# A change to a kernel

A Trainium2 kernel in raw Bass. Each change is traced through the code before it is run; then its result is given, and at the end why.

## The kernel

This version passes the check below. Lines that stand in the diff are not repeated here, as marked.

~~~python
from contextlib import ExitStack
import concourse.bass as bass
from concourse import mybir
F32 = mybir.dt.float32
F32R = mybir.dt.float32r
I32 = mybir.dt.int32
# ... lines 7 to 41 stand in the diff
    GROUPS = NF // FEATS
    RING = 6
    SPLIT = 3
    QUARTERS = 4
    SLOTS = P // QUARTERS
    ROWS_Q = P // QUARTERS
    NB = 2
    BATCH_G = ROWS_Q // NB
    WRAP = DELTAS
    WIDE = NF + WRAP
# ... lines 52 to 61 stand in the diff
        def pb(name, shape):
            return ctx.enter_context(nc.psum_tensor(name, shape, F32))
        def sem(name):
            return ctx.enter_context(nc.semaphore(name))
        w1_high = sb("w1_high", [P, CHUNKS, HID1], F32R)
        w1_low = sb("w1_low", [P, CHUNKS, HID1], F32R)
        w2_high = sb("w2_high", [P, C1, HID2], F32R)
        w2_low = sb("w2_low", [P, C1, HID2], F32R)
        b1_sb = sb("b1_sb", [P, C1])
        b2_rows = sb("b2_rows", [P, HID2])
        w3_rows = sb("w3_rows", [P, HID2])
        identity = sb("identity", [P, P])
        w_stage = sb("w_stage", [P, STAGES, HID1])
        idx = sb("idx", [P, TILES, NF], I32)
        gathered = sb("gathered", [P, RING, FEATS, D])
        emb = [sb(f"emb_{k}", [P, P, NF]) for k in range(2)]
# ... lines 78 to 85 stand in the diff
        hid1 = sb("hid1", [P, HID1])
        hid1_t = hid1[:].rearrange("p (c b) -> p c b", c=C1)
        hid1_high = sb("hid1_high", [P, C1, P], F32R)
        hid1_low = sb("hid1_low", [P, C1, P], F32R)
        hid1_high_f32 = hid1_high[:].bitcast(F32)
        hid2 = sb("hid2", [P, HID2])
# ... lines 92 to 130 stand in the diff
        bias2_done = sem("bias2_done")
        y_ready = sem("y_ready")
# ... lines 133 to 161 stand in the diff
            def load_weight(n):
                kind, c, rows = STAGED[n]
                wait(sp, w_low_done, n - STAGES + 1)
                slot = n % STAGES
                if kind == "w1" and c < NF:
                    src, dst = w_dense[c * P:(c + 1) * P, :], w_stage[:, slot, :]
                elif kind == "w1":
                    src = w_pairs[pair_base[c - NF]:pair_base[c - NF] + rows, :]
                    dst = w_stage[0:rows, slot, :]
                else:
# ... lines 172 to 192 stand in the diff
            sp.dma_start(idx[:, 0:1, :], ids_t[:, 0:1, :]).then_inc(ids_loaded[0], 16)
            sp.dma_start(identity[:], eye).then_inc(identity_loaded, 16)
# ... lines 195 to 223 stand in the diff
            pool.wait_ge(ids_loaded[0], 16)
            for t in range(TILES):
                if t == 1:
                    pool.wait_ge(ids_loaded[1], 16)
                for g in range(GROUPS):
                    slot = ring_slot(t, g)
                    wait(pool, group_transposed, t * GROUPS + g - RING + 1)
                    for k in range(FEATS):
                        f = g * FEATS + k
                        pool.indirect_dma_start(
# ... lines 234 to 244 stand in the diff
                kind, c, rows = STAGED[n]
                slot = n % STAGES
                act.wait_ge(w_loaded[slot], (n // STAGES + 1) * 16)
                if kind == "w1":
                    dst, src = w1_high[0:rows, c, :], w_stage[0:rows, slot, :]
                else:
                    dst = w2_high[:, c:c + 2, :].rearrange("p c n -> p (c n)")
                    src = w_stage[:, slot, :]
                nc.scalar.activation(dst, src, ACT.Copy).then_inc(w_high_done, 1)
# ... lines 254 to 267 stand in the diff
                        weight_high(n)
                act.wait_ge(group_transposed, t * GROUPS + g + 1)
                if t == LAST and g == GROUPS - 1:
                    copy_whole(t, g)
                    copy_high(t, g)
# ... lines 273 to 291 stand in the diff
                    nc.scalar.activation(hid1_t[:, c, :], p_hid1_t[:, c, :], ACT.Relu,
                                         bias=b1_sb[:, c:c + 1]).then_inc(hid1_relu_done, 1)
# ... lines 294 to 334 stand in the diff
            def weight_low(n):
                kind, c, rows = STAGED[n]
                slot = n % STAGES
                dve.wait_ge(w_high_done, n + 1)
                if kind == "w1":
                    dst, src = w1_low[0:rows, c, :], w_stage[0:rows, slot, :]
                    high = w1_high[:].bitcast(F32)[0:rows, c, :]
                else:
                    dst = w2_low[:, c:c + 2, :].rearrange("p c n -> p (c n)")
                    src = w_stage[:, slot, :]
                    high = w2_high[:].bitcast(F32)[:, c:c + 2, :].rearrange("p c n -> p (c n)")
                nc.vector.tensor_tensor(dst, src, high, ALU.subtract).then_inc(w_low_done, 1)
            def group_low(t, g):
                s = t * GROUPS + g
                if t == 0:
                    for n in range(FEATS * g, FEATS * (g + 1)):
# ... lines 351 to 369 stand in the diff
                nc.vector.tensor_copy(hid1[:], p_hid1[t % 2][:]).then_inc(hid1_copied, 1)
# ... lines 371 to 382 stand in the diff
                half = HID1 // 2
                for h in range(2):
                    nc.vector.tensor_copy(hid1[:, h * half:(h + 1) * half],
                                          p_hid1[t % 2][:, h * half:(h + 1) * half]).then_inc(hid1_copied, 1)
            def last_hid1_split(t):
                dve.wait_ge(hid2_done, t)
                for c in range(C1):
                    dve.wait_ge(hid1_relu_done, t * C1 + c + 1)
                    nc.vector.tensor_copy(hid1_high[:, c, :], hid1_t[:, c, :]).then_inc(hid1_high_done, 1)
                    dve.wait_ge(hid1_high_done, t + 1 + c)
                    nc.vector.tensor_tensor(hid1_low[:, c, :], hid1_t[:, c, :], hid1_high_f32[:, c, :],
                                            ALU.subtract).then_inc(hid1_low_done, 1)
            def layer3(t):
                dve.wait_ge(hid2_done, t + 1)
                wait(dve, y_ready, t)
                nc.vector.tensor_tensor(hid2[:], p_hid2[:, 0:HID2], b2_rows[:], ALU.add).then_inc(bias2_done, 1)
                dve.wait_ge(bias2_done, t + 1)
                wait(dve, y_stored, (t - 1) * 16)
# ... lines 401 to 449 stand in the diff
            def three_passes(dst, high, low, w_high, w_low, start, stop):
                nc.tensor.matmul(dst, high, w_high, start=start, stop=False)
                nc.tensor.matmul(dst, high, w_low, start=False, stop=False)
                return nc.tensor.matmul(dst, low, w_high, start=False, stop=stop)
            def layer1_group(t, g, par, first=False):
                s = t * GROUPS + g
                if g == 0:
                    wait(pe, hid1_copied, t - 1)
                pe.wait_ge(group_low_done, s + 1)
                for k in range(FEATS):
                    f = g * FEATS + k
                    if first:
                        pe.wait_ge(w_low_done, f + 1)
                    last = three_passes(p_hid1[par][:], emb_high[:, g % SPLIT, k, :], emb_low[:, g % SPLIT, k, :],
# ... lines 464 to 476 stand in the diff
                wait(pe, hid1_relu_done, t * C1)
                for c in range(C1):
                    last = nc.tensor.transpose(p_hid1_t[:, c, :], hid1[:, c * P:(c + 1) * P], identity[:])
                last.then_inc(hid1_transposed, 1)
            def last_transpose_hid1(t):
                for half in range(2):
                    pe.wait_ge(hid1_copied, t + 1 + half)
                    for c in range(half * C1 // 2, (half + 1) * C1 // 2):
                        last = nc.tensor.transpose(last_hid1_t[half][:, c, :], hid1[:, c * P:(c + 1) * P],
                                                   identity[:])
                    last.then_inc(hid1_transposed, 1)
            def layer2(t, by_chunk=False):
                wait(pe, bias2_done, t)
                for c in range(C1):
                    if by_chunk or c == 0:
                        pe.wait_ge(hid1_low_done, t + 1 + c)
                    last = three_passes(p_hid2[:, 0:HID2], hid1_high[:, c, :], hid1_low[:, c, :],
                                        w2_high[:, c, :], w2_low[:, c, :], c == 0, c == C1 - 1)
                last.then_inc(hid2_done, 1)
            def pair_products(t, par, calls):
# ... lines 497 to 551 stand in the diff
                layer2(t, by_chunk=True)
            pe.wait_ge(identity_loaded, 16)
            pe.wait_ge(zeroed, 1)
# ... lines 555 to 561 stand in the diff
                    tile(2 * i + 2 + k, k)
            tile(LAST - 1, 0)
            last_tile(LAST, 1)
N_TABLES = 27
def kernel(**inputs):
    import numpy as np
    import concourse.bacc as bacc
    from concourse.bass_utils import run_bass_kernel_spmd
# ... lines 570 to 582 stand in the diff
        "w3": np.asarray(inputs["W_top3"]).reshape(-1),
        "eye": np.eye(P, dtype=np.float32),
    }
    for f in range(N_TABLES):
        arrays[f"tbl_{f}"] = np.asarray(inputs[f"tbl_{f}"])
    arrays = {k + "_dram": np.ascontiguousarray(v) for k, v in arrays.items()}
# ... lines 589 to 595 stand in the diff
~~~

## The check

Each version is built for the chip and then run in the instruction-level simulator with its race detector on. The run must end, and the outputs must be finite and agree with the reference within bounds. A version can fail by a data race, a semaphore race, a deadlock, NaN or inf, wrong values, a read of memory that it has not written, or a refusal by the build. The simulator fills memory that was never written with NaN and refuses most reads of bytes that still belong to an earlier tile.

## Change 1, to the kernel above

~~~diff
--- before.py
+++ after.py
@@ -7,35 +7,33 @@
 ACT = mybir.ActivationFunctionType
 ALU = mybir.AluOpType
 P = 128
-def pair_layout(features, ctx_rows):
+def pair_layout(features):
     deltas = (features - 1) // 2
     per_chunk = features // 3
     first_pair = features * P
     first_ctx = first_pair + features * (features - 1) // 2
-    room = P - per_chunk * deltas
-    ctx_in_chunk = [min(room, ctx_rows), ctx_rows - min(room, ctx_rows), 0]
-    rows, taken = [], 0
+    rows = []
     for c in range(3):
-        rows.append([first_ctx + taken + k for k in range(ctx_in_chunk[c])])
-        taken += ctx_in_chunk[c]
         for i in range(c * per_chunk, (c + 1) * per_chunk):
             for delta in range(1, deltas + 1):
                 a, b = sorted((i, (i + delta) % features))
-                rows[c].append(first_pair + a * features - a * (a + 1) // 2 + b - a - 1)
-    return rows, ctx_in_chunk
-def dlrm_tower(nc, ids, tables, ctx_t, w_dense, w_pairs, b1_t, w2, b2, w3, eye, out):
+                rows.append(first_pair + a * features - a * (a + 1) // 2 + b - a - 1)
+            rows.append(first_ctx + i)
+    return rows
+def dlrm_tower(nc, ids, tables, ctx_rows, w_dense, w_pairs, b1_t, w2, b2, w3, eye, out):
     B, NF = ids.shape
     D = tables[0].shape[1]
     HID1 = w_dense.shape[1]
     HID2 = w2.shape[1]
     TILES = B // P
-    CTX = ctx_t.shape[0]
+    CTX = ctx_rows.shape[1]
     assert D == P and B % P == 0 and TILES % 2 == 0 and TILES >= 6 and NF == 27
     assert HID1 == 512 and HID2 <= 512 and HID1 % P == 0
-    pair_rows, ctx_in_chunk = pair_layout(NF, CTX)
     DELTAS = (NF - 1) // 2
     ROWS_I = NF // 3
-    K_PAIR = [len(r) for r in pair_rows]
+    assert CTX == NF
+    ROW = DELTAS + 1
+    K_PAIR = ROWS_I * ROW
     CHUNKS = NF + 3
     C1 = HID1 // P
     FEATS = 3
@@ -52,10 +50,11 @@
     STAGES = 6
     CALLS = 8
     PER_CALL = ROWS_Q // CALLS
+    SEQUENCE = [0, 1, 2, 3, 4, 5, "pairs", 6, 7, 8]
+    STEPS = len(SEQUENCE)
     ids_t = ids.rearrange("(t p) f -> p t f", p=P)
+    ctx_t = ctx_rows.rearrange("(t p) n -> p t n", p=P)
     out_t = out.rearrange("(t p) o -> t p o", p=P)
-    pairs_d = nc.dram_tensor("pairs_dram", [QUARTERS, SLOTS, WIDE, ROWS_Q], F32, kind="Internal")
-    pairs_rows = pairs_d.ap().rearrange("s r c g -> (s r) c g")
     with ExitStack() as ctx:
         def sb(name, shape, dt=F32):
             return ctx.enter_context(nc.sbuf_tensor(name, shape, dt))
@@ -78,8 +77,9 @@
         emb_high = sb("emb_high", [P, SPLIT, FEATS, P], F32R)
         emb_low = sb("emb_low", [P, SPLIT, FEATS, P], F32R)
         emb_high_f32 = emb_high[:].bitcast(F32)
-        prod = sb("prod", [P, NF, ROWS_Q])
-        inter = sb("inter", [P, 3, P])
+        ctx_sb = sb("ctx_sb", [P, TILES, CTX])
+        products = sb("products", [P, WIDE, ROWS_Q])
+        pairs = sb("pairs", [P, NF, ROW])
         inter_high = sb("inter_high", [P, 3, P], F32R)
         inter_low = sb("inter_low", [P, 3, P], F32R)
         inter_high_f32 = inter_high[:].bitcast(F32)
@@ -92,39 +92,34 @@
         y = sb("y", [P, 2, 1])
         p_hid1 = [pb(f"p_hid1_{k}", [P, HID1]) for k in range(2)]
         p_group = [pb(f"p_group_{k}", [P, 4, P]) for k in range(2)]
-        p_prod = [pb(f"p_prod_{k}", [P, 512]) for k in range(2)]
+        p_prod = pb("p_prod", [P, NB, 512])
         p_hid1_t = pb("p_hid1_t", [P, C1, P])
         p_hid2 = pb("p_hid2", [P, 512])
-        last_hid1_t = [p_hid1_t, p_group[0]]
+        last_hid1_t = [p_hid1_t, p_group[1]]
         identity_loaded = sem("identity_loaded")
         consts_loaded = sem("consts_loaded")
         w_loaded = [sem(f"w_loaded_{k}") for k in range(STAGES)]
         ids_loaded = [sem(f"ids_loaded_{k}") for k in range(2)]
         group_gathered = [sem(f"group_gathered_{k}") for k in range(RING)]
-        prod_stored = sem("prod_stored")
-        wrap_stored = sem("wrap_stored")
-        ctx_loaded = sem("ctx_loaded")
-        pairs_loaded = sem("pairs_loaded")
-        last_chunk_loaded = [sem(f"last_chunk_{c}_loaded") for c in range(3)]
-        last_quarter_loaded = sem("last_quarter_loaded")
         y_stored = sem("y_stored")
         group_transposed = sem("group_transposed")
         group_used = sem("group_used")
-        prod_bank_done = sem("prod_bank_done")
+        products_done = sem("products_done")
+        pairs_transposed = sem("pairs_transposed")
         hid1_done = sem("hid1_done")
         hid1_transposed = sem("hid1_transposed")
         hid2_done = sem("hid2_done")
         w_high_done = sem("w_high_done")
         group_high_done = sem("group_high_done")
         group_copied = sem("group_copied")
-        prod_copied_act = sem("prod_copied_act")
         inter_high_done = sem("inter_high_done")
         hid1_relu_done = sem("hid1_relu_done")
         hid1_high_done = sem("hid1_high_done")
         zeroed = sem("zeroed")
         w_low_done = sem("w_low_done")
         group_low_done = sem("group_low_done")
-        prod_copied_dve = sem("prod_copied_dve")
+        rows_done = sem("rows_done")
+        pairs_placed = sem("pairs_placed")
         inter_low_done = sem("inter_low_done")
         hid1_copied = sem("hid1_copied")
         hid1_low_done = sem("hid1_low_done")
@@ -133,29 +128,23 @@
         def wait(eng, s, value):
             if not isinstance(value, int) or value > 0:
                 eng.wait_ge(s, value)
-        W1_CHUNKS = [("w1", c, P if c < NF else K_PAIR[c - NF]) for c in range(CHUNKS)]
+        W1_CHUNKS = [("w1", c, P if c < NF else K_PAIR) for c in range(CHUNKS)]
         W2_PAIRS = [("w2", c, P) for c in range(0, C1, 2)]
         STAGED = W1_CHUNKS + W2_PAIRS
-        pair_base = [sum(K_PAIR[:c]) for c in range(3)]
-        CTX_DMAS = sum(1 for n in ctx_in_chunk if n)
-        PAIR_DMAS = 3 * QUARTERS
-        LAST_ORDER = (1, 0, 2)
+        pair_base = [c * K_PAIR for c in range(3)]
         LAST = TILES - 1
-        CONSTS = 3
+        CONSTS = 4
         def ring_slot(t, g):
             return (t * GROUPS + g) % RING
-        def bank_of(t, g):
-            return p_group[(t * GROUPS + g) % 2][:, 0:FEATS, :]
-        def product_copy(b):
-            src = p_prod[b][:, 0:BATCH_G * NF].rearrange("p (g c) -> p g c", c=NF)
-            return prod[:, :, b * BATCH_G:(b + 1) * BATCH_G].rearrange("p c g -> p g c"), src
-        def load_pairs(eng, c, loaded, quarters=range(QUARTERS)):
-            for s in quarters:
-                lo, i0 = ctx_in_chunk[c], c * ROWS_I
-                src = bass.AP(pairs_d, ((s * SLOTS + i0) * WIDE + i0 + 1) * ROWS_Q,
-                              [[(WIDE + 1) * ROWS_Q, ROWS_I], [ROWS_Q, DELTAS], [1, ROWS_Q]])
-                eng.dma_start(inter[lo:lo + ROWS_I * DELTAS, c, s * ROWS_Q:(s + 1) * ROWS_Q],
-                              src).then_inc(loaded, 16)
+        def bank_of(g):
+            return p_group[SEQUENCE.index(g) % 2][:, 0:FEATS, :]
+        pairs_bank = p_group[SEQUENCE.index("pairs") % 2][:, 0:3, :]
+        last_pairs_bank = p_group[0][:, 0:3, :]
+        def steps(first_tile=0):
+            return [(t, n) for t in range(first_tile, TILES) for n in SEQUENCE if t or n != "pairs"]
+        def chunk_columns(c):
+            return pairs[:, c * ROWS_I:(c + 1) * ROWS_I, :].rearrange("p i n -> p (i n)")
+        diagonals = bass.AP(products, ROWS_Q, [[WIDE * ROWS_Q, P], [ROWS_Q + 1, NF], [ROWS_Q, DELTAS]])
         block = ctx.enter_context(nc.Block())
         @block.sync
         def _(sp):
@@ -172,21 +161,6 @@
                     src = w2.rearrange("(c p) n -> p c n", p=P)[:, c:c + 2, :]
                     dst = w_stage[:, slot, :].rearrange("p (c n) -> p c n", c=2)
                 sp.dma_start(dst, src).then_inc(w_loaded[slot], 16)
-            def load_ctx(t):
-                wait(sp, inter_low_done, t)
-                k = 0
-                for c in range(3):
-                    n = ctx_in_chunk[c]
-                    if n:
-                        sp.dma_start(inter[0:n, c, :],
-                                     ctx_t[k:k + n, t * P:(t + 1) * P]).then_inc(ctx_loaded, 16)
-                        k += n
-            def store_products(t):
-                sp.wait_ge(prod_copied_act, t + 1)
-                sp.wait_ge(prod_copied_dve, t + 1)
-                wait(sp, pairs_loaded, t * (PAIR_DMAS * 16))
-                sp.dma_start(pairs_rows[:, 0:NF, :], prod[:]).then_inc(prod_stored, 16)
-                sp.dma_start(pairs_rows[:, NF:WIDE, :], prod[:, 0:WRAP, :]).then_inc(wrap_stored, 16)
             def store_y(t):
                 sp.wait_ge(y_ready, t + 1)
                 sp.dma_start(out_t[t], y[:, t % 2, :]).then_inc(y_stored, 16)
@@ -195,29 +169,14 @@
             for n in range(STAGES):
                 load_weight(n)
             sp.dma_start(idx[:, 1:TILES, :], ids_t[:, 1:TILES, :]).then_inc(ids_loaded[1], 16)
+            sp.dma_start(ctx_sb[:], ctx_t).then_inc(consts_loaded, 16)
             sp.dma_start(b1_sb[:], b1_t).then_inc(consts_loaded, 16)
             sp.dma_start(b2_rows[:], b2.partition_broadcast(P)).then_inc(consts_loaded, 16)
             sp.dma_start(w3_rows[:], w3.partition_broadcast(P)).then_inc(consts_loaded, 16)
             for n in range(STAGES, len(STAGED)):
                 load_weight(n)
-            sp.wait_ge(zeroed, 1)
-            for t in range(LAST):
-                load_ctx(t)
-                store_products(t)
-                sp.wait_ge(prod_stored, (t + 1) * 16)
-                sp.wait_ge(wrap_stored, (t + 1) * 16)
-                for c in range(3):
-                    load_pairs(sp, c, pairs_loaded)
-                if t > 0:
-                    store_y(t - 1)
-            load_ctx(LAST)
-            store_products(LAST)
-            sp.wait_ge(prod_stored, TILES * 16)
-            sp.wait_ge(wrap_stored, TILES * 16)
-            load_pairs(sp, 1, last_chunk_loaded[1])
-            load_pairs(sp, 2, last_chunk_loaded[2], range(QUARTERS - 1))
-            store_y(LAST - 1)
-            store_y(LAST)
+            for t in range(TILES):
+                store_y(t)
             sp.wait_ge(y_stored, TILES * 16)
         @block.gpsimd
         def _(pool):
@@ -234,11 +193,6 @@
                             gathered[:, slot, k, :], None, tables[f],
                             bass.IndirectOffsetOnAxis(ap=idx[:, t, f:f + 1], axis=0),
                         ).then_inc(group_gathered[slot], 16)
-            pool.wait_ge(inter_low_done, LAST)
-            pool.wait_ge(prod_stored, TILES * 16)
-            load_pairs(pool, 0, last_chunk_loaded[0])
-            pool.wait_ge(wrap_stored, TILES * 16)
-            load_pairs(pool, 2, last_quarter_loaded, [QUARTERS - 1])
         @block.scalar
         def _(act):
             def weight_high(n):
@@ -254,14 +208,14 @@
             def copy_high(t, g):
                 s = t * GROUPS + g
                 wait(act, group_used, s - SPLIT + 1)
-                nc.scalar.activation(emb_high[:, s % SPLIT, :, :], bank_of(t, g),
+                nc.scalar.activation(emb_high[:, s % SPLIT, :, :], bank_of(g),
                                      ACT.Copy).then_inc(group_high_done, 1)
             def copy_whole(t, g):
                 if g == 0:
-                    wait(act, prod_bank_done, (t - 1) * NB)
+                    wait(act, products_done, t - 1)
                 f0 = g * FEATS
                 nc.scalar.activation(emb[t % 2][:, :, f0:f0 + FEATS].rearrange("p b f -> p f b"),
-                                     bank_of(t, g), ACT.Copy).then_inc(group_copied, 1)
+                                     bank_of(g), ACT.Copy).then_inc(group_copied, 1)
             def group_copies(t, g):
                 if t == 0:
                     for n in range(FEATS * g, FEATS * (g + 1)):
@@ -273,19 +227,16 @@
                 else:
                     copy_high(t, g)
                     copy_whole(t, g)
-                if t == 0 and g == GROUPS - 1:
-                    for n in range(NF, len(STAGED)):
-                        weight_high(n)
-            def copy_products(t):
-                act.wait_ge(prod_bank_done, t * NB + 1)
-                wait(act, prod_stored, t * 16)
-                wait(act, wrap_stored, t * 16)
-                nc.scalar.activation(*product_copy(0), ACT.Copy).then_inc(prod_copied_act, 1)
-            def inter_to_high(t):
-                act.wait_ge(pairs_loaded, (t + 1) * (PAIR_DMAS * 16))
-                act.wait_ge(ctx_loaded, (t + 1) * (CTX_DMAS * 16))
+            def pairs_high(t):
+                act.wait_ge(pairs_transposed, t + 1)
                 wait(act, hid1_done, t)
-                nc.scalar.activation(inter_high[:], inter[:], ACT.Copy).then_inc(inter_high_done, 1)
+                nc.scalar.activation(inter_high[:], pairs_bank, ACT.Copy).then_inc(inter_high_done, 1)
+            def last_pairs_high(t):
+                act.wait_ge(hid1_done, t)
+                for c in range(3):
+                    act.wait_ge(pairs_transposed, t + 1 + c)
+                    nc.scalar.activation(inter_high[0:K_PAIR, c, :], last_pairs_bank[0:K_PAIR, c, :],
+                                         ACT.Copy).then_inc(inter_high_done, 1)
             def relu1(t):
                 act.wait_ge(hid1_transposed, t + 1)
                 for c in range(C1):
@@ -294,41 +245,30 @@
                 act.wait_ge(hid1_relu_done, (t + 1) * C1)
                 wait(act, hid2_done, t)
                 nc.scalar.activation(hid1_high[:], hid1_t, ACT.Copy).then_inc(hid1_high_done, 1)
-            def last_inter_to_high(t):
-                act.wait_ge(ctx_loaded, (t + 1) * (CTX_DMAS * 16))
-                act.wait_ge(hid1_done, t)
-                for c in LAST_ORDER:
-                    by_gpsimd = 1 if c == 2 else 0
-                    act.wait_ge(last_chunk_loaded[c], (QUARTERS - by_gpsimd) * 16)
-                    if by_gpsimd:
-                        act.wait_ge(last_quarter_loaded, 16)
-                    nc.scalar.activation(inter_high[:, c, :], inter[:, c, :], ACT.Copy).then_inc(inter_high_done, 1)
             def last_relu1(t):
                 for c in range(C1):
                     half = c // (C1 // 2)
                     act.wait_ge(hid1_transposed, t + 1 + half)
                     nc.scalar.activation(hid1_t[:, c, :], last_hid1_t[half][:, c, :], ACT.Relu,
                                          bias=b1_sb[:, c:c + 1]).then_inc(hid1_relu_done, 1)
-            act.wait_ge(zeroed, 1)
+            order = steps()
             group_copies(0, 0)
             group_copies(0, 1)
-            for t in range(TILES):
-                for g in range(GROUPS):
-                    ahead = t * GROUPS + g + 2
-                    if ahead < TILES * GROUPS:
-                        group_copies(ahead // GROUPS, ahead % GROUPS)
-                    if g == 0 and t == 0:
-                        act.wait_ge(consts_loaded, CONSTS * 16)
-                    if g == 0 and t >= 2:
-                        relu1(t - 2)
-                    if g == 1 and t >= 1:
-                        copy_products(t - 1)
-                    if g == GROUPS - 2 and 1 <= t < LAST:
-                        inter_to_high(t - 1)
-            inter_to_high(LAST - 1)
-            copy_products(LAST)
+            for k, (t, n) in enumerate(order):
+                if k + 2 < len(order):
+                    ahead_t, ahead = order[k + 2]
+                    if ahead == "pairs":
+                        pairs_high(ahead_t - 1)
+                    else:
+                        group_copies(ahead_t, ahead)
+                if n == 0 and t == 0:
+                    act.wait_ge(consts_loaded, CONSTS * 16)
+                if n == 0 and t >= 2:
+                    relu1(t - 2)
+                if t == 1 and n != "pairs" and NF + n < len(STAGED):
+                    weight_high(NF + n)
             relu1(LAST - 1)
-            last_inter_to_high(LAST)
+            last_pairs_high(LAST)
             last_relu1(LAST)
         @block.vector
         def _(dve):
@@ -351,19 +291,29 @@
                         weight_low(n)
                 dve.wait_ge(group_high_done, s + 1)
                 dve.wait_ge(group_copied, s + 1)
-                nc.vector.tensor_tensor(emb_low[:, s % SPLIT, :, :], bank_of(t, g),
+                nc.vector.tensor_tensor(emb_low[:, s % SPLIT, :, :], bank_of(g),
                                         emb_high_f32[:, s % SPLIT, :, :], ALU.subtract).then_inc(group_low_done, 1)
-                if t == 0 and g == GROUPS - 1:
-                    for n in range(NF, len(STAGED)):
-                        weight_low(n)
-            def copy_products(t):
-                dve.wait_ge(prod_bank_done, t * NB + 2)
-                wait(dve, prod_stored, t * 16)
-                wait(dve, wrap_stored, t * 16)
-                nc.vector.tensor_copy(*product_copy(1)).then_inc(prod_copied_dve, 1)
-            def inter_to_low(t):
+            def products_to_rows(t):
+                by_feature = p_prod[:, :, 0:BATCH_G * NF].rearrange("p b (g c) -> p c b g", c=NF)
+                rows = products[:].rearrange("p c (b g) -> p c b g", b=NB)
+                dve.wait_ge(products_done, t + 1)
+                wait(dve, pairs_placed, 2 * t)
+                nc.vector.transpose(rows[:, 0:NF], by_feature).then_inc(rows_done, 1)
+                nc.vector.transpose(rows[:, NF:WIDE], by_feature[:, 0:WRAP]).then_inc(rows_done, 1)
+                dve.wait_ge(rows_done, 2 * (t + 1))
+                wait(dve, pairs_transposed, t)
+                nc.vector.tensor_copy(pairs[:, :, 0:DELTAS], diagonals).then_inc(pairs_placed, 1)
+                nc.vector.tensor_copy(pairs[:, :, DELTAS], ctx_sb[:, t, :]).then_inc(pairs_placed, 1)
+            def pairs_low(t):
                 dve.wait_ge(inter_high_done, t + 1)
-                nc.vector.tensor_tensor(inter_low[:], inter[:], inter_high_f32, ALU.subtract).then_inc(inter_low_done, 1)
+                nc.vector.tensor_tensor(inter_low[:], pairs_bank, inter_high_f32,
+                                        ALU.subtract).then_inc(inter_low_done, 1)
+            def last_pairs_low(t):
+                for c in range(3):
+                    k = K_PAIR
+                    dve.wait_ge(inter_high_done, t + 1 + c)
+                    nc.vector.tensor_tensor(inter_low[0:k, c, :], last_pairs_bank[0:k, c, :],
+                                            inter_high_f32[0:k, c, :], ALU.subtract).then_inc(inter_low_done, 1)
             def copy_hid1(t):
                 dve.wait_ge(hid1_done, t + 1)
                 wait(dve, hid1_low_done, t)
@@ -371,12 +321,6 @@
             def hid1_to_low(t):
                 dve.wait_ge(hid1_high_done, t + 1)
                 nc.vector.tensor_tensor(hid1_low[:], hid1_t, hid1_high_f32, ALU.subtract).then_inc(hid1_low_done, 1)
-            def last_inter_to_low(t, arrivals):
-                for n in arrivals:
-                    c = LAST_ORDER[n]
-                    dve.wait_ge(inter_high_done, t + 1 + n)
-                    nc.vector.tensor_tensor(inter_low[:, c, :], inter[:, c, :], inter_high_f32[:, c, :],
-                                            ALU.subtract).then_inc(inter_low_done, 1)
             def last_copy_hid1(t):
                 dve.wait_ge(hid1_done, t + 1)
                 dve.wait_ge(hid1_low_done, t)
@@ -401,49 +345,65 @@
                 nc.vector.scalar_tensor_tensor(out=hid2[:], in0=hid2[:], scalar=0.0, in1=w3_rows[:],
                                                op0=ALU.max, op1=ALU.mult,
                                                accum_out=y[:, t % 2, :]).then_inc(y_ready, 1)
-            for bank in p_prod:
-                nc.vector.memset(bank[:], 0.0)
-            nc.vector.memset(inter[:], 0.0).then_inc(zeroed, 1)
-            dve.wait_ge(zeroed, 1)
+            nc.vector.memset(p_prod[:], 0.0).then_inc(zeroed, 1)
+            order = steps()
             group_low(0, 0)
             group_low(0, 1)
-            for t in range(TILES):
-                for g in range(GROUPS):
-                    ahead = t * GROUPS + g + 2
-                    if ahead < TILES * GROUPS:
-                        group_low(ahead // GROUPS, ahead % GROUPS)
-                    if g == 0 and t == 0:
-                        dve.wait_ge(consts_loaded, CONSTS * 16)
-                    if g == 1 and t >= 2:
-                        hid1_to_low(t - 2)
-                    if g == 2 and t >= 1:
-                        copy_products(t - 1)
-                    if g == 4 and t >= 2:
-                        layer3(t - 2)
-                    if g == GROUPS - 2 and 1 <= t < LAST:
-                        inter_to_low(t - 1)
-                        copy_hid1(t - 1)
-            inter_to_low(LAST - 1)
-            copy_products(LAST)
+            for k, (t, n) in enumerate(order):
+                if k + 2 < len(order):
+                    ahead_t, ahead = order[k + 2]
+                    if ahead == "pairs":
+                        pairs_low(ahead_t - 1)
+                    else:
+                        group_low(ahead_t, ahead)
+                if n == 0 and t == 0:
+                    dve.wait_ge(consts_loaded, CONSTS * 16)
+                if t == 1 and n != "pairs" and NF + n < len(STAGED):
+                    weight_low(NF + n)
+                if n == 1 and t >= 2:
+                    hid1_to_low(t - 2)
+                if n == 2 and t >= 1:
+                    products_to_rows(t - 1)
+                if n == 4 and t >= 2:
+                    layer3(t - 2)
+                if n == 6 and 1 <= t < LAST:
+                    copy_hid1(t - 1)
+            products_to_rows(LAST)
             copy_hid1(LAST - 1)
             hid1_to_low(LAST - 1)
-            last_inter_to_low(LAST, [0])
+            last_pairs_low(LAST)
             layer3(LAST - 1)
-            last_inter_to_low(LAST, [1, 2])
             last_copy_hid1(LAST)
             last_hid1_split(LAST)
             layer3(LAST)
         @block.tensor
         def _(pe):
             def transpose_group(t, g, par):
-                s = t * GROUPS + g
+                at = SEQUENCE.index(g)
                 slot = ring_slot(par, g)
                 pe.wait_ge(group_gathered[slot], (landings(t, g, par)) * (FEATS * 16))
-                wait(pe, group_low_done, s - 1)
+                if at >= 2 and SEQUENCE[at - 2] == "pairs" and not (isinstance(t, int) and t == 0):
+                    pe.wait_ge(inter_low_done, t)
+                elif at < 2:
+                    wait(pe, group_low_done, t * GROUPS + g - 1)
+                else:
+                    before = [n for n in SEQUENCE[:at - 1] if n != "pairs"][-1]
+                    pe.wait_ge(group_low_done, t * GROUPS + before + 1)
                 for k in range(FEATS):
-                    last = nc.tensor.transpose(p_group[(par * GROUPS + g) % 2][:, k, :], gathered[:, slot, k, :],
-                                               identity[:])
+                    last = nc.tensor.transpose(bank_of(g)[:, k, :], gathered[:, slot, k, :], identity[:])
                 last.then_inc(group_transposed, 1)
+            def transpose_pairs(t):
+                before = SEQUENCE[SEQUENCE.index("pairs") - 2]
+                pe.wait_ge(pairs_placed, 2 * (t + 1))
+                pe.wait_ge(group_low_done, (t + 1) * GROUPS + before + 1)
+                for c in range(3):
+                    last = nc.tensor.transpose(pairs_bank[0:K_PAIR, c, :], chunk_columns(c), identity[:])
+                last.then_inc(pairs_transposed, 1)
+            def last_transpose_pairs(t):
+                pe.wait_ge(pairs_placed, 2 * (t + 1))
+                for c in range(3):
+                    nc.tensor.transpose(last_pairs_bank[0:K_PAIR, c, :], chunk_columns(c),
+                                        identity[:]).then_inc(pairs_transposed, 1)
             def landings(t, g, par):
                 first = (par * GROUPS + g) // RING + 1
                 return first + (t - par) * GROUPS // RING if isinstance(t, int) else first + (t - par) // 2 * 3
@@ -464,13 +424,13 @@
                                         w1_high[:, f, :], w1_low[:, f, :], f == 0, False)
                 last.then_inc(group_used, 1)
             def layer1_pairs(t, par, by_chunk=False):
-                for n, c in enumerate(LAST_ORDER if by_chunk else range(3)):
-                    if by_chunk or n == 0:
-                        pe.wait_ge(inter_low_done, t + 1 + n)
-                    k = K_PAIR[c]
+                for c in range(3):
+                    if by_chunk or c == 0:
+                        pe.wait_ge(inter_low_done, t + 1 + c)
+                    k = K_PAIR
                     last = three_passes(p_hid1[par][:], inter_high[0:k, c, :], inter_low[0:k, c, :],
                                         w1_high[0:k, NF + c, :], w1_low[0:k, NF + c, :], False,
-                                        n == 2)
+                                        c == 2)
                 last.then_inc(hid1_done, 1)
             def transpose_hid1(t):
                 pe.wait_ge(hid1_copied, t + 1)
@@ -497,55 +457,64 @@
                 for n in calls:
                     if n == 0:
                         pe.wait_ge(group_copied, (t + 1) * GROUPS)
-                        wait(pe, prod_copied_act, t)
-                    if n == CALLS // NB:
-                        wait(pe, prod_copied_dve, t)
+                        wait(pe, rows_done, 2 * t)
                     b, k0 = n // (CALLS // NB), n % (CALLS // NB) * PER_CALL
                     for k in range(k0, k0 + PER_CALL):
                         for s in range(QUARTERS):
                             x = emb[par][:, s * ROWS_Q + b * BATCH_G + k, :]
-                            last = nc.tensor.matmul(p_prod[b][s * SLOTS:s * SLOTS + NF, k * NF:(k + 1) * NF],
+                            last = nc.tensor.matmul(p_prod[s * SLOTS:s * SLOTS + NF, b, k * NF:(k + 1) * NF],
                                                     x, x, start=True, stop=True)
-                    if n % (CALLS // NB) == CALLS // NB - 1:
-                        last.then_inc(prod_bank_done, 1)
+                    if n == CALLS - 1:
+                        last.then_inc(products_done, 1)
             def tile(t, par, depth=2):
                 other = (par + 1) % 2
-                for g in range(GROUPS):
-                    if g < GROUPS - 2:
-                        transpose_group(t, g + 2, par)
+                order = [n for n in SEQUENCE if depth or n != "pairs"]
+                for at, n in enumerate(order):
+                    if at + 2 >= len(order):
+                        transpose_group(t + 1, at + 2 - len(order), other)
+                    elif order[at + 2] == "pairs":
+                        transpose_pairs(t - 1)
                     else:
-                        transpose_group(t + 1, g + 2 - GROUPS, other)
-                    layer1_group(t, g, par, depth == 0)
-                    if g == 0 and depth >= 1:
+                        transpose_group(t, order[at + 2], par)
+                    if n == "pairs":
+                        if depth == 1:
+                            pe.wait_ge(w_low_done, len(STAGED))
+                        layer1_pairs(t - 1, other)
+                    else:
+                        layer1_group(t, n, par, depth == 0)
+                    if n == 0 and depth >= 1:
                         pair_products(t - 1, other, [3, 4, 5])
-                    if g == 1 and depth >= 1:
+                    if n == 1 and depth >= 1:
                         pair_products(t - 1, other, [6, 7])
-                    if g == 2 and depth >= 2:
+                    if n == 2 and depth >= 2:
                         layer2(t - 2)
-                    if g == GROUPS - 2 and depth >= 1:
-                        layer1_pairs(t - 1, other)
-                    if g == GROUPS - 1:
+                    if n == GROUPS - 1:
                         pair_products(t, par, [0, 1, 2])
                         if depth >= 1:
                             transpose_hid1(t - 1)
             def last_tile(t, par):
                 other = (par + 1) % 2
-                for g in range(GROUPS - 1):
-                    if g < GROUPS - 3:
-                        transpose_group(t, g + 2, par)
-                    layer1_group(t, g, par)
-                    if g == 0:
+                for at, n in enumerate(SEQUENCE[:-1]):
+                    ahead = SEQUENCE[at + 2] if at + 2 < STEPS - 1 else None
+                    if ahead == "pairs":
+                        transpose_pairs(t - 1)
+                    elif ahead is not None:
+                        transpose_group(t, ahead, par)
+                    if n == "pairs":
+                        layer1_pairs(t - 1, other)
+                    else:
+                        layer1_group(t, n, par)
+                    if n == 0:
                         pair_products(t - 1, other, [3, 4, 5])
-                    if g == 1:
+                    if n == 1:
                         pair_products(t - 1, other, [6, 7])
-                    if g == 2:
+                    if n == 2:
                         layer2(t - 2)
-                    if g == GROUPS - 3:
-                        transpose_group(t, GROUPS - 1, par)
+                transpose_group(t, GROUPS - 1, par)
                 pair_products(t, par, range(CALLS))
-                layer1_pairs(t - 1, other)
                 layer1_group(t, GROUPS - 1, par)
                 transpose_hid1(t - 1)
+                last_transpose_pairs(t)
                 layer2(t - 1)
                 layer1_pairs(t, par, by_chunk=True)
                 last_transpose_hid1(t)
@@ -555,7 +524,6 @@
             transpose_group(0, 0, 0)
             transpose_group(0, 1, 0)
             tile(0, 0, depth=0)
-            pe.wait_ge(w_low_done, len(STAGED))
             tile(1, 1, depth=1)
             with pe.Fori(0, TILES // 2 - 2) as i:
                 for k in range(2):
@@ -570,13 +538,14 @@
     nc = bacc.Bacc("TRN2", target_bir_lowering=False, num_devices=1)
     w1 = np.asarray(inputs["W_top1"])
     dense_ctx = np.asarray(inputs["dense_ctx"])
-    pair_rows, _ = pair_layout(N_TABLES, dense_ctx.shape[1])
-    pair_rows = np.array([r for chunk in pair_rows for r in chunk])
+    pair_rows = pair_layout(N_TABLES)
+    padding = N_TABLES - dense_ctx.shape[1]
+    w_padded = np.concatenate([w1, np.zeros((padding, w1.shape[1]), w1.dtype)])
     arrays = {
         "ids": np.asarray(inputs["ids"]),
-        "ctx_t": np.ascontiguousarray(dense_ctx.T),
+        "ctx_rows": np.pad(dense_ctx, ((0, 0), (0, padding))),
         "w_dense": np.ascontiguousarray(w1[:N_TABLES * P]),
-        "w_pairs": np.ascontiguousarray(w1[pair_rows]),
+        "w_pairs": np.ascontiguousarray(w_padded[np.array(pair_rows)]),
         "b1_t": np.ascontiguousarray(np.asarray(inputs["b_top1"]).reshape(-1, P).T),
         "w2": np.asarray(inputs["W_top2"]),
         "b2": np.asarray(inputs["b_top2"]),
@@ -589,7 +558,7 @@
     aps = {k[:-5]: nc.dram_tensor(k, v.shape, mybir.dt.from_np(v.dtype), kind="ExternalInput").ap()
            for k, v in arrays.items()}
     out = nc.dram_tensor("out_dram", (dense_ctx.shape[0], 1), F32, kind="ExternalOutput").ap()
-    dlrm_tower(nc, aps["ids"], [aps[f"tbl_{f}"] for f in range(N_TABLES)], aps["ctx_t"], aps["w_dense"],
+    dlrm_tower(nc, aps["ids"], [aps[f"tbl_{f}"] for f in range(N_TABLES)], aps["ctx_rows"], aps["w_dense"],
                aps["w_pairs"], aps["b1_t"], aps["w2"], aps["b2"], aps["w3"], aps["eye"], out)
     r = run_bass_kernel_spmd(nc, [arrays], core_ids=[0])
     return r.results[0]["out_dram"]
~~~

### Trace

1. The diff in order, without judgement.
- Layout: each pair chunk becomes 9 features × (13 pairs + 1 context row). `ROW` = 14 and `K_PAIR` = 126.
- `SEQUENCE`: a "pairs" step is put between groups 5 and 6. The DRAM scratch `pairs_d` goes.
- SBUF: `prod` and `inter` go. `ctx_sb`, `products` [P, 40, 32] and `pairs` [P, 27, 14] come.
- PSUM: `p_prod` becomes one two-bank tensor. Pairs are transposed into `p_group[0]`, and `last_hid1_t[1]` moves to `p_group[1]`.
- Semaphores: the store and load semaphores go. `products_done`, `pairs_transposed`, `rows_done` and `pairs_placed` come, and `CONSTS` is 4.
- SP and Pool lose the scratch DMAs. SP's context loads, one set per tile before, become one load into `ctx_sb`.
- ACT and DVE: new loops over `steps()`, `pairs_high`/`pairs_low`, `products_to_rows` and the `last_` forms. Weights 27..31 are split in tile 1.
- PE: `transpose_pairs`, `last_transpose_pairs`, new waits and new step order.
- Host: padded context and reordered `w_pairs`.

2. Layout. The weight rows per feature are 13 pairs and then `first_ctx + i`. `pairs[:, :, 0:DELTAS]` and `pairs[:, :, DELTAS]` use the same order. A chunk is 9 × 14 = 126 columns, and `pair_base` is c·126 of 378 rows. Context is padded to 27 columns, and W1 gets the same number of zero rows. These agree.

3. `products_to_rows`. `by_feature` is [128, 27, 2, 16] with c step 1, b step 512 and g step 27. Partition 32s+i holds feature i, and each c supplies 32 samples, so one 32×32 block transpose leaves sample 32s+16b+g on the partition and feature i at position i of row c. The Trainium skill says the Vector engine's transpose works in 32×32 blocks, which is what is needed here. Rows 27..31 of each quadrant come from the memset of `p_prod`, and PE waits `zeroed` before any product, so they are written first.

4. The diagonal AP is 32 + 33i + 32d = 32(i+d+1) + i: row i+1+d, column i. Its last element is 32+858+384 = 1274, below 1280. Rows 27..39 come from the second transpose. The copy waits `rows_done` ≥ 2(t+1), so both have landed. Overwriting `products` waits `pairs_placed` ≥ 2t, and overwriting `pairs` waits `pairs_transposed` ≥ t.

5. Constants: context, b1, b2 and w3 are four DMAs, 64 in all. `CONSTS * 16` is 64, and DVE waits for it at (0,0), before `products_to_rows(0)`.

6. Banks by step index: groups 0..5 take 0,1,0,1,0,1, pairs 0, groups 6,7,8 take 1,0,1. Tile 0 skips pairs, so groups 5 and 6 both use bank 1. Is group 6 held? `before` = 5 and PE waits `group_low_done` ≥ 6, so yes. Group 7 in tile 0 waits 6, and bank 0's last user, group 4, needs only 5. For t=1, pairs wait 9+5 = 14 (group 4) and group 7 waits `inter_low_done` ≥ 1. Group 0 of tile t waits 9t−1, which is group 7 of the previous tile; group 1 waits 9t, which is group 8.

7. Can tile 1 deadlock? PE at step 4 transposes pairs(0), needing `pairs_placed` ≥ 2 (DVE at (1,2), after products finished on PE at step 1) and `group_low_done` ≥ 14 (DVE at (1,2), before the products). ACT at (1,4) runs `pairs_high(0)` and then `weight_high(31)`. DVE at (1,4) runs `pairs_low(0)` and then `weight_low(31)`. PE's `w_low_done` ≥ 32 is at the pairs step, and nothing earlier there needs it. Middle tiles follow the same order, so no cycle appears.

8. Full-bank `pairs_high` reads partitions 126 and 127, which `transpose_pairs` does not write. Group 4's transpose wrote them, finite, and the matmul reads only `0:k`. In middle tiles ACT's read waits `pairs_transposed` after the third transpose, DVE's read waits `inter_high_done`, and PE's next write to the bank waits `inter_low_done`. The three engines take turns.

9. `p_prod`: products of tile t wait `rows_done` ≥ 2t, so DVE has left both banks. `products_done` rises once, after call 7. `emb[t % 2]` is rewritten after `products_done` ≥ t−1, which covers tile t−2. Closed.

10. The last tile. `last_transpose_pairs` first needs bank 0 free: its last user is group 7, and `layer1_group(LAST, 7)` waited 9·LAST+8. That holds. It then issues three transposes, each with `.then_inc(pairs_transposed, 1)`, all into `last_pairs_bank = p_group[0][:, 0:3, :]`. Three chunks of 512 bytes are 1536 bytes, inside one 2 KiB bank.

11. Does anything keep ACT off that bank while PE writes it? ACT waits `pairs_transposed` ≥ LAST+1+c. For c=0 that is met by the first transpose, so ACT's read of chunk 0 is unordered with PE's writes of chunks 1 and 2. For c=1 it is unordered with chunk 2. The bytes differ; the bank and quadrants are the same. The Trainium skill's PSUM page says two engines on one bank × quadrant collide even at disjoint columns, and asks for guarding by bank.

12. Does timing hide it? `pairs_placed` precedes `copy_hid1(LAST - 1)` on DVE, so PE runs the three transposes directly after `transpose_hid1`, while ACT still has `relu1(LAST - 1)` with four activations and a copy. PE may well finish first in time. That is not an order: no semaphore states it.

13. The second pair is ACT and DVE. After chunk 0 ACT raises `inter_high_done` to LAST+1 and goes on to read chunk 1. DVE's `last_pairs_low` waits only LAST+1+c, so it reads chunk 0 while ACT reads chunk 1 or 2 of the same bank. DVE arrives after `hid1_to_low`, a 512-element subtract that starts when `relu1` ends, as ACT starts its three chunks; overlap with a later chunk is likely. The same skill page counts read against read as a collision.

14. By contrast, `last_hid1_t` uses two separate banks for its two halves. Moving half 1 to `p_group[1]` is safe: group 8's `group_low` was waited by `layer1_group(LAST, 8)`.

15. Counts at the end: `inter_low_done` LAST+1..LAST+3 matches `t + 1 + c`. `hid1_done` ≥ LAST guards `inter_high`. The stores of `y` keep their order.

16. SBUF space in bytes, where formable, with HID2 = 256 from the two-chunk staging: W1 122880, W2 8192, biases and w3 2064, identity 512, stage 12288, gathered 9216, emb 27648, emb high/low 9216, products 5120, pairs 1512, inter high/low 3072, hid1 three 6144, hid2 1024, y 8. The sum is 208896, plus 216 per tile for `idx` and `ctx_sb`. Against about 208 KiB usable, up to about 18 tiles fit. The batch size is not printed, so this stays a risk and not a finding.

17. Weighing: layout, counts, bank turns in steady state and progress all close. What does not close is the last tile's per-chunk handover inside `p_group[0]`: PE write against ACT read, and ACT read against DVE read, with nothing ordering them by bank. The forecast is a PSUM bank conflict reported as a data race; the remaining doubt is whether the detector judges by order or by overlap in time, and the space total.

Verdict before the run: it fails with a data race (chance of passing: 36 in 100).

### Result

The version failed with a semaphore race.

~~~text
SemaphoreRace: DVE (I-2680) waits for semaphore $116 y_stored >= 16, which can be met by SP (I-118) (incremented it to 16) and also by SP (I-120) (incremented it to 32): on hardware the wait may pass after either.
~~~

## Trying a fix

The message concerns `wait(dve, y_stored, (t - 1) * 16)` in `layer3(2)`: DVE I-2680 wants 16. SP I-118, the store of tile 0, brings `y_stored` to 16, and SP I-120, the store of tile 1, brings it to 32. The second store waits only for `y_ready >= 2`, met by `layer3(1)` before I-2680, so it is ordered neither after the wait nor after the first store's increments. Increments of two stores in flight can mix. The fault was set off by `for t in range(TILES):` / `store_y(t)`: it replaced an SP loop that waited for scratch DMAs between stores. A repair must order each store's increments after the previous ones. A wait inside `store_y` covers every tile, so all later DVE waits too; step 15 considered only the stores' program order.

~~~diff
--- before.py
+++ after.py
@@ -164,4 +164,5 @@
             def store_y(t):
                 sp.wait_ge(y_ready, t + 1)
+                wait(sp, y_stored, t * 16)
                 sp.dma_start(out_t[t], y[:, t % 2, :]).then_inc(y_stored, 16)
             sp.dma_start(idx[:, 0:1, :], ids_t[:, 0:1, :]).then_inc(ids_loaded[0], 16)
~~~

Store t is now issued only after `y_stored` reached 16t, so every increment beyond a counted value follows the counted ones. No cycle is added: the wait needs only stores already issued, and SP has no other work left. The final wait for `TILES * 16` stays right. The remaining risk is the fault of steps 11 to 13, the shared bank in the last tile, which this message came too early to show; it weighs against a pass. Chance of passing: 68 in 100.

The patched version failed with a data race.

~~~text
PsumBankConflict: PSUM bank conflict (core 0): Activation READ(p_group_0) and the earlier PE WRITE(p_group_0) both use PSUM bank 2, partitions 0-31, and nothing orders them: the earlier instruction is PE instruction #4187 and engine Activation is only synchronized with PE instructions through #4185. Two engines may not access one 2048-byte PSUM bank within the same 32-partition quadrant at the same time, reads included and whether or not their bytes overlap (here partitions 0-125 on PE and 0-125 on Activation): the bank is one single-ported RAM per partition and the hardware does not arbitrate. On trn2 the NEFF runs to completion and NRT reports TRAINIUM_NC_ERROR_TYPE_PSUM_COLLISION (NRT_EXEC_COMPLETED_WITH_ERR, code 1004), a colliding read can return corrupted data and a colliding Activation or DVE write is mostly dropped; measured for every pairing of a PE write, an Activation read or write and a DVE read or write in one block, clean across quadrants and across banks. Order the two with a semaphore wait, or put them on different banks. (neuron-cc's scheduler fences such pairs, in a
~~~

### A second try, on top of the first

The first fault is gone: the `y_stored` message no longer appears, and another fault it hid now shows, the one forecast in steps 10 to 13. Activation reads `p_group_0` while synchronized with PE only through #4185, whereas the conflicting PE write is #4187, likely the third transpose of `last_transpose_pairs`. `last_pairs_high` waits `t + 1 + c`, so its first read is released by the first transpose; chunks 1 and 2 go to the same bank and quadrants. The printed text is cut at its end. `last_pairs_low` has the same slip: `inter_high_done >= t + 1 + c` lets DVE read beside Activation's next chunk. Each loop must wait for its producer's third increment, `t + 3`. Splitting chunks over banks would not separate all three, since `p_group[1]` is also needed by `last_hid1_t`.

~~~diff
--- before.py
+++ after.py
@@ -236,5 +236,5 @@
                 act.wait_ge(hid1_done, t)
                 for c in range(3):
-                    act.wait_ge(pairs_transposed, t + 1 + c)
+                    act.wait_ge(pairs_transposed, t + 3)
                     nc.scalar.activation(inter_high[0:K_PAIR, c, :], last_pairs_bank[0:K_PAIR, c, :],
                                          ACT.Copy).then_inc(inter_high_done, 1)
@@ -313,5 +313,5 @@
                 for c in range(3):
                     k = K_PAIR
-                    dve.wait_ge(inter_high_done, t + 1 + c)
+                    dve.wait_ge(inter_high_done, t + 3)
                     nc.vector.tensor_tensor(inter_low[0:k, c, :], last_pairs_bank[0:k, c, :],
                                             inter_high_f32[0:k, c, :], ALU.subtract).then_inc(inter_low_done, 1)
~~~

PE now writes all three chunks, then Activation reads them, then DVE. Both counters end at LAST + 3, so the waits can be met, and PE issues its three transposes without needing either reader; no cycle arises. Nothing writes `p_group[0]` afterwards. `layer1_pairs` still takes `inter_low_done` chunk by chunk. Other printed banks change hands through full waits. What remains is a fault in left-out lines or in values not yet compared. Chance of passing: 86 in 100.

The patched version passed the check.

The patched version passes, so both faults are gone for the check; it was not run on a chip. No run tested the two waits of the second patch apart. It cures both by order, giving up the overlap of PE, Activation and DVE across the last chunks. "must wait for its producer's third increment" and "would not separate all three" are false: after `products_to_rows(LAST)`, the two banks of `p_prod` are free beside `p_group[0]`. "A repair must order each store's increments" is too strong: two semaphores, by `t % 2`, would do.

## Why change 1 failed

On a semaphore shared by several DMAs, an increment that a `>=` wait does not count is safe only when ordered after the wait or after the increments it counts. The Trainium skill's DMA page gives the chip's reason: a DMA's 16 increments come from engines that finish independently. Before the change, SP's waits on `prod_stored` and `wrap_stored` stood between stores 0 and 1. A chip is exposed: slot 0 of `y` could be overwritten while store 0 still reads it, though `layer3(2)` runs about a tile after `layer3(1)`.

The second rule is the PSUM page's: accesses of two engines to one bank × quadrant need an order, even at disjoint columns and for two reads. A count of one finished chunk orders nothing after that chunk.

The trace in hindsight. Step 15 went wrong: "The stores of `y` keep their order." It took issue order on SP for completion order, and the `y_stored` wait in `layer3` was never evaluated. Step 17 carried the slip on by saying that the counts close.

Step 1 noted that SP loses the scratch DMAs but did not list the waits that went with them. Likely the checker took those later completions as ordering the earlier store.

Steps 11 to 13 named the bank conflict in `p_group[0]`, and the verdict forecast it as a data race. The first run stopped at the semaphore race before it. The second run then reported the write against read of step 11, so that finding was right. The read against read of step 13 was mended in the same patch, and no run reported it by itself.

To carry over. When a change removes DMAs and their waits from a queue, take each remaining wait on a semaphore shared by several DMAs of that queue, put in its nonzero values, and check that the increments of every DMA it does not count are ordered after the wait or after the increments it counts. When a handover goes chunk by chunk, check that the chunks lie in separate PSUM banks or quadrants, or that an order holds between the engines' accesses to each bank × quadrant.
